# A change to a kernel

A Trainium2 kernel in Tile. Each change is traced through the code before it is run; then its result is given, and at the end why.

## The inputs

The reference program's inputs, by name, type and shape:

~~~text
x: float32 [128, 128, 256]
adj: float32 [128, 128, 128]
L0_gnn_w_se: float32 [3, 256]
L0_gnn_b_se: float32 [3]
L0_gnn_conv1_w: float32 [256, 256, 1]
L0_gnn_bn1_g: float32 [256]
L0_gnn_bn1_b: float32 [256]
L0_gnn_bn1_m: float32 [256]
L0_gnn_bn1_v: float32 [256]
L0_gnn_conv2_w: float32 [256, 256, 17]
L0_gnn_bn2_g: float32 [256]
L0_gnn_bn2_b: float32 [256]
L0_gnn_bn2_m: float32 [256]
L0_gnn_bn2_v: float32 [256]
L0_gnn_w_msg: float32 [256, 256]
L0_gnn_b_msg: float32 [256]
L0_gnn_w_ih: float32 [768, 512]
L0_gnn_b_ih: float32 [768]
L0_gnn_w_hh: float32 [768, 256]
L0_gnn_b_hh: float32 [768]
L1_gnn_W1: float32 [5, 256, 512]
L1_gnn_b1: float32 [5, 512]
L1_gnn_W2: float32 [5, 512, 256]
L1_gnn_b2: float32 [5, 256]
L1_gnn_fusion_w: float32 [5]
~~~

## The kernel

This version passes the check below.

~~~python
from contextlib import ExitStack
import concourse.bass as bass
import concourse.tile as tile
from concourse import mybir
from concourse.masks import make_identity
from concourse._compat import with_exitstack
F32 = mybir.dt.float32
AF = mybir.ActivationFunctionType
ALU = mybir.AluOpType
AX = mybir.AxisListType
P = 128
EPS = 1e-5
KW = 17
PAD = 8
BB = 4
PART = 16
NN = 25
HID = 512
GROUPS = [
    (25, 4, [(0, 25)]),
    (9, 8, [(0, 9)]),
    (7, 16, [(0, 1), (9, 6)]),
    (6, 16, [(6, 3), (12, 3)]),
    (6, 16, [(3, 3), (9, 3)]),
]
V_BN1, V_BN2, V_IH, V_HH, V_B1, V_B2 = 0, 8, 16, 22, 28, 48
NV = 58
STOP = object()
@with_exitstack
def gnn_kernel(ctx: ExitStack, tc: tile.TileContext, io, out: bass.AP):
    nc = tc.nc
    x, adjT = io["x"], io["adjT"]
    B, N, D = x.shape
    C = D // P
    NBLK = B // BB
    T = BB * N
    cst = ctx.enter_context(tc.tile_pool(name="cst", bufs=1))
    wk = ctx.enter_context(tc.tile_pool(name="wk", bufs=1))
    l1 = ctx.enter_context(tc.tile_pool(name="l1", bufs=2))
    psum = ctx.enter_context(tc.tile_pool(name="psum", bufs=8, space=bass.MemoryType.PSUM))
    def bank():
        return psum.tile([P, 512], F32, tag="bank", name="bank")
    loaded = {}
    def load(i):
        xt = wk.tile([P, BB, D], F32, tag="xt", name="xt", bufs=3)
        nc.sync.dma_start(xt, x[i * BB:(i + 1) * BB].rearrange("b n d -> n b d"))
        at = wk.tile([P, BB, N], F32, tag="at", name="at", bufs=2)
        nc.sync.dma_start(at, adjT[i * BB:(i + 1) * BB].rearrange("b m n -> m b n"))
        loaded[i] = xt, at
    load(0)
    vec = cst.tile([P, NV], F32)
    nc.sync.dma_start(vec, io["vec"])
    wse3 = cst.tile([P, C, 3], F32)
    nc.sync.dma_start(wse3, io["wse"].rearrange("(c p) o -> p c o", p=P))
    bse = cst.tile([67, 1], F32)
    nc.gpsimd.memset(bse, 0.0)
    for r in (0, 32, 64):
        nc.sync.dma_start(bse[r:r + 3, :], io["bse"])
    wc1 = cst.tile([P, C, D], F32)
    nc.sync.dma_start(wc1, io["wc1"].rearrange("(c p) o -> p c o", p=P))
    wc2 = cst.tile([P, C, KW, D], F32)
    wc2_v = io["wc2"].rearrange("(c p) k o -> p c k o", p=P)
    for k0, k1 in ((8, 12), (12, 17), (0, 4), (4, 8)):
        for c in range(C):
            nc.sync.dma_start(wc2[:, c, k0:k1, :], wc2_v[:, c, k0:k1, :])
    wms = cst.tile([P, C, D], F32)
    nc.sync.dma_start(wms, io["wms"].rearrange("(c p) o -> p c o", p=P))
    bms = cst.tile([P, D], F32)
    nc.sync.dma_start(bms, bass.AP(tensor=io["bms"].tensor, offset=io["bms"].offset, ap=[[0, P], [1, D]]))
    wih = cst.tile([P, 2 * C, 3 * D], F32)
    nc.sync.dma_start(wih, io["wih"].rearrange("(c p) o -> p c o", p=P))
    whh = cst.tile([P, C, 3 * D], F32)
    nc.sync.dma_start(whh, io["whh"].rearrange("(c p) o -> p c o", p=P))
    w1 = cst.tile([P, 5, C, HID], F32)
    w2 = cst.tile([P, 5, HID // P, D], F32)
    fw = cst.tile([P, 5], F32)
    nc.sync.dma_start(fw, bass.AP(tensor=io["fw"].tensor, offset=io["fw"].offset, ap=[[0, P], [1, 5]]))
    ident = cst.tile([P, P], F32)
    make_identity(nc, ident)
    mhalf = cst.tile([P, BB], F32)
    nc.gpsimd.memset(mhalf, -0.5)
    wse = cst.tile([P, C, 67], F32)
    nc.gpsimd.memset(wse, 0.0)
    for r in (0, 32, 64):
        nc.vector.tensor_copy(wse[:, :, r:r + 3], wse3)
    lt = cst.tile([67, T], F32)
    rt = cst.tile([67, T], F32)
    nc.gpsimd.memset(lt, 0.0)
    nc.gpsimd.memset(rt, 0.0)
    nc.gpsimd.memset(lt[32:35, :], -1.0)
    nc.gpsimd.memset(rt[64:67, :], -1.0)
    bn = []
    for j, v0 in enumerate((V_BN1, V_BN2)):
        g, b, m, v = (vec[:, v0 + 2 * q:v0 + 2 * q + 2] for q in range(4))
        ve = cst.tile([P, C], F32, name=f"bnve{j}")
        nc.vector.tensor_scalar(ve, v, EPS, None, op0=ALU.add)
        rs = cst.tile([P, C], F32, name=f"bnrs{j}")
        nc.gpsimd.tensor_tensor(rs, ve, mhalf[:, :C], op=ALU.pow)
        sc = cst.tile([P, C], F32, name=f"bnsc{j}")
        nc.vector.tensor_mul(sc, g, rs)
        ms = cst.tile([P, C], F32, name=f"bnms{j}")
        nc.vector.tensor_mul(ms, m, sc)
        sh = cst.tile([P, C], F32, name=f"bnsh{j}")
        nc.vector.tensor_sub(sh, b, ms)
        bn.append((sc, sh))
    (sc1, sh1), (sc2, sh2) = bn
    brz = cst.tile([P, 4], F32)
    nc.vector.tensor_add(brz, vec[:, V_IH:V_IH + 4], vec[:, V_HH:V_HH + 4])
    fmx = cst.tile([P, 1], F32)
    nc.vector.reduce_max(fmx, fw, axis=AX.X)
    fsb = cst.tile([P, 5], F32)
    nc.vector.tensor_scalar(fsb, fw, fmx, None, op0=ALU.subtract)
    fex = cst.tile([P, 5], F32)
    nc.scalar.activation(fex, fsb, AF.Exp)
    fsm = cst.tile([P, 1], F32)
    nc.vector.reduce_sum(fsm, fex, axis=AX.X)
    frc = cst.tile([P, 1], F32)
    nc.vector.reciprocal(frc, fsm)
    nw = cst.tile([P, 5], F32)
    nc.vector.tensor_scalar(nw, fex, frc, None, op0=ALU.mult)
    bmask = {}
    for s, nb, _ in GROUPS:
        if s in bmask:
            continue
        bm = cst.tile([P, nb], F32, name=f"bm{s}")
        nc.gpsimd.memset(bm, 1.0)
        nc.gpsimd.affine_select(out=bm, in_=bm, compare_op=ALU.is_ge, fill=0.0, base=0,
                                pattern=[[-s, nb]], channel_multiplier=1)
        nc.gpsimd.affine_select(out=bm, in_=bm, compare_op=ALU.is_ge, fill=0.0, base=s - 1,
                                pattern=[[s, nb]], channel_multiplier=-1)
        bmask[s] = bm
    def layernorm(dst, src, n):
        st = wk.tile([P, BB, 6], F32, tag="st", name="st", bufs=2)
        mv = wk.tile([P, BB, 2], F32, tag="mv", name="mv", bufs=2)
        for b in range(BB):
            nc.vector.bn_stats(st[:n, b, :], src[:n, b, :])
            nc.vector.bn_aggr(mv[:n, b, :], st[:n, b, :])
        ve = wk.tile([P, BB], F32, tag="ve", name="ve", bufs=2)
        nc.vector.tensor_scalar(ve[:n], mv[:n, :, 1], EPS, None, op0=ALU.add)
        rs = wk.tile([P, BB], F32, tag="rs", name="rs", bufs=2)
        nc.gpsimd.tensor_tensor(rs[:n], ve[:n], mhalf[:n], op=ALU.pow)
        for b in range(BB):
            nc.vector.tensor_scalar(dst[:n, b, :], src[:n, b, :], mv[:n, b, 0:1], rs[:n, b:b + 1],
                                    op0=ALU.subtract, op1=ALU.mult)
    hts, h1s, A_s, xcs, msgs, outs = {}, {}, {}, {}, {}, {}
    def norm_in(i):
        xt, _ = loaded[i]
        ln = wk.tile([P, BB, D], F32, tag="ln", name="ln", bufs=2)
        layernorm(ln, xt, P)
        ht = wk.tile([P, C, T], F32, tag="ht", name="ht", bufs=2)
        for c in range(C):
            ps = bank()
            for b in range(BB):
                nc.tensor.transpose(ps[:, b * N:(b + 1) * N], ln[:, b, c * P:(c + 1) * P], ident)
            if c:
                nc.vector.tensor_scalar(ht[:, c, :], ps, 0.0, None, op0=ALU.max)
            else:
                nc.scalar.activation(ht[:, c, :], ps, AF.Relu)
        hts[i] = ht
    def conv1(i):
        ht = hts[i]
        h1 = wk.tile([P, C, T], F32, tag="h1", name="h1")
        for o in range(C):
            ps = bank()
            for c in range(C):
                nc.tensor.matmul(ps, wc1[:, c, o * P:(o + 1) * P], ht[:, c, :], start=c == 0, stop=c == C - 1)
            nc.scalar.activation(h1[:, o, :], ps, AF.Relu, bias=sh1[:, o:o + 1], scale=sc1[:, o:o + 1])
        h1s[i] = h1
    def conv2(i, between):
        ht = hts[i]
        h1 = h1s.pop(i)
        xc = wk.tile([P, C, T], F32, tag="xc", name="xc")
        taps = [(k, c) for k in [PAD] + [k for k in range(KW) if k != PAD] for c in range(C)]
        for o in range(C):
            ps = bank()
            pv = ps.rearrange("p (b n) -> p b n", b=BB)
            for j, (k, c) in enumerate(taps):
                off = k - PAD
                n0, n1 = max(0, -off), N - max(0, off)
                src = h1[:, c, :].rearrange("p (b n) -> p b n", b=BB)
                nc.tensor.matmul(pv[:, :, n0:n1], wc2[:, c, k, o * P:(o + 1) * P], src[:, :, n0 + off:n1 + off],
                                 start=j == 0, stop=j == len(taps) - 1)
                if j % 8 == 7:
                    between(o, j // 8)
            u = wk.tile([P, T], F32, tag="el", name="u", bufs=6)
            nc.vector.scalar_tensor_tensor(u, ps, sc2[:, o:o + 1], ht[:, o, :], op0=ALU.mult, op1=ALU.add)
            nc.scalar.activation(xc[:, o, :], u, AF.Relu, bias=sh2[:, o:o + 1])
        xcs[i] = xc
    def edge_terms(i):
        ht = hts[i]
        ps = bank()
        for c in range(C):
            nc.tensor.matmul(ps[:67, :], wse[:, c, :], ht[:, c, :], start=c == 0, stop=c == C - 1)
        nc.vector.tensor_scalar(lt[0:3, :], ps[0:3, :], bse[0:3, :], 2.0, op0=ALU.add, op1=ALU.mult)
        nc.vector.tensor_scalar(rt[0:3, :], ps[0:3, :], bse[0:3, :], None, op0=ALU.add)
        nc.scalar.activation(rt[32:35, :], ps[32:35, :], AF.Square, bias=bse[32:35, :])
        nc.scalar.activation(lt[64:67, :], ps[64:67, :], AF.Square, bias=bse[64:67, :])
    def edges(i):
        _, at = loaded[i]
        pd = bank()
        for b in range(BB):
            s = slice(b * N, (b + 1) * N)
            nc.tensor.matmul(pd[:, s], lt[:, s], rt[:, s], start=True, stop=True)
        e = wk.tile([P, BB, N], F32, tag="e", name="e", bufs=2)
        nc.scalar.activation(e.rearrange("p b n -> p (b n)"), pd, AF.Exp)
        nc.vector.tensor_mul(e, e, at)
        A_s[i] = e
    def messages(i):
        ht = hts[i]
        msg = wk.tile([P, BB, D], F32, tag="msg", name="msg")
        for h in range(BB // 2):
            ps = bank()
            pv = ps.rearrange("p (b d) -> p b d", b=2)
            for bb in range(2):
                b = 2 * h + bb
                for c in range(C):
                    nc.tensor.matmul(pv[:, bb, :], ht[:, c, b * N:(b + 1) * N], wms[:, c, :],
                                     start=c == 0, stop=c == C - 1)
            mh = msg[:, 2 * h:2 * h + 2, :]
            nc.vector.tensor_tensor(mh, pv, bms[:, None, :].to_broadcast([P, 2, D]), op=ALU.add)
            nc.scalar.activation(mh, mh, AF.Relu)
        msgs[i] = msg
    def gates(i, between):
        ht, xc, e, msg = hts.pop(i), xcs.pop(i), A_s.pop(i), msgs.pop(i)
        xn = wk.tile([P, C, T], F32, tag="xn", name="xn")
        for c in range(C):
            ps = bank()
            for b in range(BB):
                nc.tensor.matmul(ps[:, b * N:(b + 1) * N], msg[:, b, c * P:(c + 1) * P], e[:, b, :],
                                 start=True, stop=True)
            if c:
                nc.vector.tensor_copy(xn[:, c, :], ps)
            else:
                nc.scalar.copy(xn[:, c, :], ps)
            between()
        hs = [ht[:, c, :] for c in range(C)]
        ins = [xc[:, c, :] for c in range(C)] + [xn[:, c, :] for c in range(C)]
        def product(col, with_in, with_h):
            ps = bank()
            terms = []
            if with_h:
                terms += [(whh[:, c, col:col + P], a) for c, a in enumerate(hs)]
            if with_in:
                terms += [(wih[:, c, col:col + P], a) for c, a in enumerate(ins)]
            for j, (w, a) in enumerate(terms):
                nc.tensor.matmul(ps, w, a, start=j == 0, stop=j == len(terms) - 1)
            between()
            return ps
        phs = [product(2 * D + q * P, False, True) for q in range(C)]
        o = wk.tile([P, C, T], F32, tag="o", name="o")
        for q in range(C):
            ph = phs[q]
            pr = product(q * P, True, True)
            r = wk.tile([P, T], F32, tag="el", name="r", bufs=6)
            nc.scalar.activation(r, pr, AF.Sigmoid, bias=brz[:, q:q + 1])
            pi = product(2 * D + q * P, True, False)
            nc.vector.scalar_tensor_tensor(r, ph, vec[:, V_HH + 4 + q:V_HH + 5 + q], r, op0=ALU.add, op1=ALU.mult)
            nn = wk.tile([P, T], F32, tag="el", name="nn", bufs=6)
            nc.vector.tensor_add(nn, pi, r)
            nc.scalar.activation(nn, nn, AF.Tanh, bias=vec[:, V_IH + 4 + q:V_IH + 5 + q])
            pz = product(D + q * P, True, True)
            z = wk.tile([P, T], F32, tag="el", name="z", bufs=6)
            nc.scalar.activation(z, pz, AF.Sigmoid, bias=brz[:, 2 + q:3 + q])
            nc.vector.tensor_sub(o[:, q, :], ht[:, q, :], nn)
            nc.vector.tensor_mul(o[:, q, :], o[:, q, :], z)
            nc.vector.tensor_add(o[:, q, :], o[:, q, :], nn)
        outs[i] = o
    def back(i, h2, f):
        xt, _ = loaded.pop(i)
        o = outs.pop(i)
        for h in range(BB // 2):
            ps = bank()
            pv = ps.rearrange("p (b d) -> p b d", b=2)
            for bb in range(2):
                b = 2 * h + bb
                for c in range(C):
                    nc.tensor.transpose(pv[:, bb, c * P:(c + 1) * P], o[:, c, b * N:(b + 1) * N], ident)
            nc.vector.tensor_add(xt[:, 2 * h:2 * h + 2, :], pv, xt[:, 2 * h:2 * h + 2, :])
        nc.gpsimd.dma_start(out[i * BB:(i + 1) * BB, NN:, :].rearrange("b n d -> n b d"), xt[NN:, :, :])
        ln = wk.tile([P, BB, D], F32, tag="ln", name="ln2", bufs=2)
        layernorm(ln, xt, NN)
        b0 = (i * BB) % PART
        for src, dst, relu in ((ln, h2, True), (xt, f, False)):
            ps = bank()
            pv = ps[:, :C * BB * NN].rearrange("p (c b n) -> p c b n", c=C, b=BB)
            for c in range(C):
                for b in range(BB):
                    nc.tensor.transpose(pv[:, c, b, :], src[:NN, b, c * P:(c + 1) * P], ident[:NN, :NN])
            if relu:
                nc.scalar.activation(dst[:, :, b0:b0 + BB, :], pv, AF.Relu)
            else:
                nc.vector.tensor_copy(dst[:, :, b0:b0 + BB, :], pv)
    def group_pack(g, part, k, adj, h2, f):
        s, nb, runs = GROUPS[g]
        b0 = k * nb
        n = nb * s
        deg = l1.tile([P, 4], F32, tag="deg", name="deg")
        nc.vector.reduce_sum(deg[:n, 0:1], adj[:n, k, :], axis=AX.X)
        nc.vector.tensor_scalar(deg[:n, 0:1], deg[:n, 0:1], 1.0, None, op0=ALU.add)
        nc.vector.tensor_scalar(deg[:n, 1:2], deg[:n, 0:1], 0.0, None, op0=ALU.is_equal)
        nc.vector.tensor_add(deg[:n, 2:3], deg[:n, 0:1], deg[:n, 1:2])
        nc.gpsimd.tensor_tensor(deg[:n, 3:4], deg[:n, 2:3], mhalf[:n, 0:1], op=ALU.pow)
        dinv = l1.tile([P, 1], F32, tag="dinv", name="dinv")
        nc.vector.tensor_sub(dinv[:n], deg[:n, 3:4], deg[:n, 1:2])
        bd = l1.tile([P, P], F32, tag="bd", name="bd")
        nc.vector.scalar_tensor_tensor(
            bd[:n, :n].rearrange("p (b m) -> p b m", b=nb), adj[:n, k:k + 1, :].to_broadcast([n, nb, s]), dinv[:n],
            bmask[s][:n, :, None].to_broadcast([n, nb, s]), op0=ALU.mult, op1=ALU.mult)
        nc.vector.scalar_tensor_tensor(bd[:n, :n], ident[:n, :n], dinv[:n], bd[:n, :n], op0=ALU.mult, op1=ALU.add)
        pt = bank()
        nc.tensor.transpose(pt[:n, :n], bd[:n, :n], ident[:n, :n])
        nt = l1.tile([P, P], F32, tag="nt", name="nt")
        nc.vector.tensor_scalar(nt[:n, :n], pt[:n, :n], dinv[:n], None, op0=ALU.mult)
        hg = l1.tile([P, C, P], F32, tag="hg", name="hg")
        for c in range(C):
            at = 0
            hv = hg[:, c, :n].rearrange("p (b m) -> p b m", b=nb)
            for r0, rn in runs:
                nc.vector.tensor_copy(hv[:, :, at:at + rn], h2[:, c, b0:b0 + nb, r0:r0 + rn])
                at += rn
        ps = bank()
        for c in range(C):
            nc.tensor.matmul(ps[:n, :], hg[:, c, :n], w1[:, g, c, :], start=c == 0, stop=c == C - 1)
        su = l1.tile([P, HID], F32, tag="su", name="su")
        nc.scalar.copy(su[:n, :], ps[:n, :])
        yield
        ph = bank()
        hh = l1.tile([P, HID // P, P], F32, tag="hh", name="hh")
        pv = ph.rearrange("p (q m) -> p q m", q=HID // P)
        for q in range(HID // P):
            nc.tensor.matmul(pv[:, q, :n], su[:n, q * P:(q + 1) * P], nt[:n, :n], start=True, stop=True)
        for q in range(HID // P):
            b1 = vec[:, V_B1 + 4 * g + q:V_B1 + 4 * g + q + 1]
            nc.vector.tensor_scalar(hh[:, q, :n], pv[:, q, :n], b1, 0.0, op0=ALU.add, op1=ALU.max)
        yield
        ps2 = bank()
        for q in range(HID // P):
            nc.tensor.matmul(ps2[:n, :D], hh[:, q, :n], w2[:, g, q, :], start=q == 0, stop=q == HID // P - 1)
        s2 = l1.tile([P, D], F32, tag="s2", name="s2")
        nc.scalar.copy(s2[:n, :], ps2[:n, :D])
        yield
        po = bank()
        og = l1.tile([P, C, P], F32, tag="og", name="og")
        for c in range(C):
            nc.tensor.matmul(po[:, c * P:c * P + n], s2[:n, c * P:(c + 1) * P], nt[:n, :n], start=True, stop=True)
        for c in range(C):
            b2 = vec[:, V_B2 + 2 * g + c:V_B2 + 2 * g + c + 1]
            nc.scalar.activation(og[:, c, :n], po[:, c * P:c * P + n], AF.Relu, bias=b2)
            at = 0
            ov = og[:, c, :n].rearrange("p (b m) -> p b m", b=nb)
            for r0, rn in runs:
                fv = f[:, c, b0:b0 + nb, r0:r0 + rn]
                nc.vector.scalar_tensor_tensor(fv, ov[:, :, at:at + rn], nw[:, g:g + 1], fv,
                                               op0=ALU.mult, op1=ALU.add)
                at += rn
        yield
    def store_nodes(part, k, f):
        nb = 4
        n = nb * NN
        ps = bank()
        for c in range(C):
            src = f[:, c, k * nb:(k + 1) * nb, :].rearrange("p b m -> p (b m)")
            nc.tensor.transpose(ps[:n, c * P:(c + 1) * P], src, ident)
        fo = l1.tile([P, D], F32, tag="fo", name="fo")
        nc.scalar.copy(fo[:n, :], ps[:n, :D])
        for b in range(nb):
            nc.gpsimd.dma_start(out[part * PART + k * nb + b, :NN, :], fo[b * NN:(b + 1) * NN, :])
        yield
    def layer1(part, h2, f):
        adjs = []
        for g, (s, nb, _) in enumerate(GROUPS):
            npk = PART // nb
            n = nb * s
            a = l1.tile([P, npk, s], F32, tag=f"adj{g}", name=f"adj{g}")
            rows = io[f"adj{g}"][part * PART * s:(part + 1) * PART * s, :]
            nc.sync.dma_start(a[:n], rows.rearrange("(k p) m -> p k m", k=npk))
            adjs.append(a)
        packs = [group_pack(g, part, k, adjs[g], h2, f)
                 for g, (_, nb, _) in enumerate(GROUPS) for k in range(PART // nb)]
        running = []
        while packs or running:
            while packs and len(running) < 2:
                running.append(packs.pop(0))
            for p in list(running):
                if next(p, STOP) is STOP:
                    running.remove(p)
                else:
                    yield
        for k in range(PART // 4):
            yield from store_nodes(part, k, f)
    per = PART // BB
    fill = iter(())
    def step(*_):
        next(fill, None)
    norm_in(0)
    load(1)
    conv1(0)
    h2 = f = None
    for i in range(NBLK):
        edge_terms(i)
        messages(i)
        def amid(o, j):
            if (o, j) == (0, 0):
                edges(i)
            elif (o, j) == (0, 1) and i:
                back(i - 1, h2, f)
            elif (o, j) == (0, 2) and i + 1 < NBLK:
                norm_in(i + 1)
            else:
                step()
        conv2(i, amid)
        if i % per == 0:
            for _ in fill:
                pass
            if i:
                fill = layer1(i // per - 1, h2, f)
            h2 = l1.tile([P, C, PART, NN], F32, tag="h2", name="h2")
            f = l1.tile([P, C, PART, NN], F32, tag="f", name="f")
        if i == 0:
            for g in range(5):
                nc.sync.dma_start(w1[:, g], io["w1"][g].rearrange("(c p) o -> p c o", p=P))
                nc.sync.dma_start(w2[:, g], io["w2"][g].rearrange("(c p) o -> p c o", p=P))
        if i + 1 < NBLK:
            conv1(i + 1)
        if i + 2 < NBLK:
            load(i + 2)
        gates(i, step)
    back(NBLK - 1, h2, f)
    for _ in fill:
        pass
    for _ in layer1(NBLK // per - 1, h2, f):
        pass
def _lay_out(a):
    import numpy as np
    cc = np.ascontiguousarray
    def cols(v):
        return v.reshape(-1, P).T
    w = {k[7:]: v for k, v in a.items() if k.startswith("L0_gnn_")}
    l = {k[7:]: v for k, v in a.items() if k.startswith("L1_gnn_")}
    d = {"x": cc(a["x"]), "adjT": cc(a["adj"].transpose(0, 2, 1))}
    d["vec"] = cc(np.concatenate(
        [cols(w[f"bn{j}_{q}"]) for j in (1, 2) for q in "gbmv"]
        + [cols(w["b_ih"]), cols(w["b_hh"]), cols(l["b1"]), cols(l["b2"])], axis=1))
    d["wse"] = cc(w["w_se"].T)
    d["bse"] = cc(w["b_se"].reshape(3, 1))
    d["wc1"] = cc(w["conv1_w"][:, :, 0].T)
    d["wc2"] = cc(w["conv2_w"].transpose(1, 2, 0))
    d["wms"] = cc(w["w_msg"].T)
    d["bms"] = cc(w["b_msg"])
    d["wih"] = cc(w["w_ih"].T)
    d["whh"] = cc(w["w_hh"].T)
    d["w1"] = cc(l["W1"])
    d["w2"] = cc(l["W2"])
    d["fw"] = cc(l["fusion_w"])
    for g, (s, _, runs) in enumerate(GROUPS):
        idx = [r0 + j for r0, rn in runs for j in range(rn)]
        d[f"adj{g}"] = cc(a["adj"][:, idx][:, :, idx].reshape(-1, s))
    return d
def kernel(**inputs):
    import numpy as np
    import concourse.bacc as bacc
    from concourse.bass_utils import run_bass_kernel_spmd
    data = _lay_out({k: np.asarray(v) for k, v in inputs.items()})
    nc = bacc.Bacc("TRN2", target_bir_lowering=False, num_devices=1)
    arrays, io = {}, {}
    for name, a in data.items():
        arrays[f"in_{name}_dram"] = a
        io[name] = nc.dram_tensor(f"in_{name}_dram", a.shape, mybir.dt.from_np(a.dtype), kind="ExternalInput").ap()
    out = nc.dram_tensor("out_0_dram", data["x"].shape, F32, kind="ExternalOutput").ap()
    with tile.TileContext(nc) as tc:
        gnn_kernel(tc, io, out)
    r = run_bass_kernel_spmd(nc, [arrays], core_ids=[0])
    return r.results[0]["out_0_dram"]
~~~

## The check

Each version is built for the chip and then run in the instruction-level simulator with its race detector on. The run must end, and the outputs must be finite and agree with the reference within bounds. A version can fail by a data race, a semaphore race, a deadlock, NaN or inf, wrong values, a read of memory that it has not written, or a refusal by the build. The simulator fills memory that was never written with NaN and refuses most reads of bytes that still belong to an earlier tile. Tile gives a tile its slot at its first write; tiles of one tag take their slots in the order in which the code first writes them, while other ready work may be reordered; a deadlock over slots is found when the kernel is built.

## Change 1, to the kernel above

~~~diff
--- before.py
+++ after.py
@@ -13,6 +13,11 @@
 KW = 17
 PAD = 8
 BB = 4
+HG = 64
+OUTW = 64
+LW = 80
+NP_ = LW // 2
+NR = 2 * LW - P
 PART = 16
 NN = 25
 HID = 512
@@ -34,20 +39,17 @@
     C = D // P
     NBLK = B // BB
     T = BB * N
+    NBH = HG // BB
+    NH = B // HG
     cst = ctx.enter_context(tc.tile_pool(name="cst", bufs=1))
-    wk = ctx.enter_context(tc.tile_pool(name="wk", bufs=1))
-    l1 = ctx.enter_context(tc.tile_pool(name="l1", bufs=2))
+    dram = ctx.enter_context(tc.tile_pool(name="dram", bufs=1, space=bass.MemoryType.DRAM))
     psum = ctx.enter_context(tc.tile_pool(name="psum", bufs=8, space=bass.MemoryType.PSUM))
     def bank():
         return psum.tile([P, 512], F32, tag="bank", name="bank")
-    loaded = {}
-    def load(i):
-        xt = wk.tile([P, BB, D], F32, tag="xt", name="xt", bufs=3)
-        nc.sync.dma_start(xt, x[i * BB:(i + 1) * BB].rearrange("b n d -> n b d"))
-        at = wk.tile([P, BB, N], F32, tag="at", name="at", bufs=2)
-        nc.sync.dma_start(at, adjT[i * BB:(i + 1) * BB].rearrange("b m n -> m b n"))
-        loaded[i] = xt, at
-    load(0)
+    def row(name, n):
+        return bass.AP(tensor=io[name].tensor, offset=io[name].offset, ap=[[0, P], [1, n]])
+    gt = cst.tile([P, LW], F32)
+    nc.sync.dma_start(gt, io["gt"])
     vec = cst.tile([P, NV], F32)
     nc.sync.dma_start(vec, io["vec"])
     wse3 = cst.tile([P, C, 3], F32)
@@ -56,56 +58,208 @@
     nc.gpsimd.memset(bse, 0.0)
     for r in (0, 32, 64):
         nc.sync.dma_start(bse[r:r + 3, :], io["bse"])
+    fd = cst.tile([P, 2 * LW], F32)
+    nc.sync.dma_start(fd, io["fd"])
+    idm = cst.tile([P, N], F32)
+    nc.sync.dma_start(idm, io["idm"])
+    idr = cst.tile([P, T], F32)
+    nc.sync.dma_start(idr, io["idr"])
     wc1 = cst.tile([P, C, D], F32)
     nc.sync.dma_start(wc1, io["wc1"].rearrange("(c p) o -> p c o", p=P))
-    wc2 = cst.tile([P, C, KW, D], F32)
-    wc2_v = io["wc2"].rearrange("(c p) k o -> p c k o", p=P)
-    for k0, k1 in ((8, 12), (12, 17), (0, 4), (4, 8)):
-        for c in range(C):
-            nc.sync.dma_start(wc2[:, c, k0:k1, :], wc2_v[:, c, k0:k1, :])
-    wms = cst.tile([P, C, D], F32)
-    nc.sync.dma_start(wms, io["wms"].rearrange("(c p) o -> p c o", p=P))
-    bms = cst.tile([P, D], F32)
-    nc.sync.dma_start(bms, bass.AP(tensor=io["bms"].tensor, offset=io["bms"].offset, ap=[[0, P], [1, D]]))
-    wih = cst.tile([P, 2 * C, 3 * D], F32)
-    nc.sync.dma_start(wih, io["wih"].rearrange("(c p) o -> p c o", p=P))
-    whh = cst.tile([P, C, 3 * D], F32)
-    nc.sync.dma_start(whh, io["whh"].rearrange("(c p) o -> p c o", p=P))
-    w1 = cst.tile([P, 5, C, HID], F32)
-    w2 = cst.tile([P, 5, HID // P, D], F32)
-    fw = cst.tile([P, 5], F32)
-    nc.sync.dma_start(fw, bass.AP(tensor=io["fw"].tensor, offset=io["fw"].offset, ap=[[0, P], [1, 5]]))
+    bnr = cst.tile([P, 4, D], F32)
+    for q, v in enumerate("gbmv"):
+        nc.sync.dma_start(bnr[:, q, :], row(f"bn1_{v}", D))
     ident = cst.tile([P, P], F32)
     make_identity(nc, ident)
-    mhalf = cst.tile([P, BB], F32)
+    mhalf = cst.tile([P, D], F32)
     nc.gpsimd.memset(mhalf, -0.5)
+    ve1 = cst.tile([P, D], F32)
+    nc.vector.tensor_scalar(ve1, bnr[:, 3, :], EPS, None, op0=ALU.add)
+    sc1 = cst.tile([P, D], F32)
+    nc.gpsimd.tensor_tensor(sc1, ve1, mhalf, op=ALU.pow)
+    nc.vector.tensor_mul(sc1, sc1, bnr[:, 0, :])
+    sh1 = cst.tile([P, D], F32)
+    nc.vector.tensor_mul(sh1, bnr[:, 2, :], sc1)
+    nc.vector.tensor_sub(sh1, bnr[:, 1, :], sh1)
+    nc.vector.tensor_mul(wc1, wc1, sc1[:, None, :].to_broadcast([P, C, D]))
+    g2, b2, m2, v2 = (vec[:, V_BN2 + 2 * q:V_BN2 + 2 * q + 2] for q in range(4))
+    ve2 = cst.tile([P, C], F32)
+    nc.vector.tensor_scalar(ve2, v2, EPS, None, op0=ALU.add)
+    sc2 = cst.tile([P, C], F32)
+    nc.gpsimd.tensor_tensor(sc2, ve2, mhalf[:, :C], op=ALU.pow)
+    nc.vector.tensor_mul(sc2, sc2, g2)
+    sh2 = cst.tile([P, C], F32)
+    nc.vector.tensor_mul(sh2, m2, sc2)
+    nc.vector.tensor_sub(sh2, b2, sh2)
+    brz = cst.tile([P, 4], F32)
+    nc.vector.tensor_add(brz, vec[:, V_IH:V_IH + 4], vec[:, V_HH:V_HH + 4])
+    wms = cst.tile([P, C, D], F32)
+    bms = cst.tile([P, D], F32)
+    wih = cst.tile([P, 2 * C, 3 * D], F32)
+    whh = cst.tile([P, C, 3 * D], F32)
+    fw = cst.tile([P, 5], F32)
+    lt = cst.tile([67, T], F32)
+    rt = cst.tile([67, T], F32)
     wse = cst.tile([P, C, 67], F32)
+    def layernorm(wk, dst, src, n):
+        st = wk.tile([P, BB, 6], F32, tag="st", name="st", bufs=2)
+        mv = wk.tile([P, BB, 2], F32, tag="mv", name="mv", bufs=2)
+        for b in range(BB):
+            nc.vector.bn_stats(st[:n, b, :], src[:n, b, :])
+            nc.vector.bn_aggr(mv[:n, b, :], st[:n, b, :])
+        ve = wk.tile([P, BB], F32, tag="ve", name="ve", bufs=2)
+        nc.vector.tensor_scalar(ve[:n], mv[:n, :, 1], EPS, None, op0=ALU.add)
+        rs = wk.tile([P, BB], F32, tag="rs", name="rs", bufs=2)
+        nc.gpsimd.tensor_tensor(rs[:n], ve[:n], mhalf[:n, :BB], op=ALU.pow)
+        for b in range(BB):
+            nc.vector.tensor_scalar(dst[:n, b, :], src[:n, b, :], mv[:n, b, 0:1], rs[:n, b:b + 1],
+                                    op0=ALU.subtract, op1=ALU.mult)
+    htd = [dram.tile([P, C, T], F32, tag=f"ht{i}", name=f"htd{i}") for i in range(NBLK)]
+    vd = [dram.tile([P, C, 8, 2, D], F32, tag=f"vd{q}", name=f"vd{q}") for q in range(NP_ // 8)]
+    yd = [dram.tile([HG, 2, LW, D], F32, tag=f"yd{h}", name=f"yd{h}") for h in range(NH)]
+    def weight_spectra(pool, c, half):
+        H = D // 2
+        w2 = pool.tile([P, H // 16, 4, P], F32, tag="w2", name="w2")
+        src = io["w2t"][:, c, half * H:(half + 1) * H, :].rearrange("k (t r j) i -> r k t j i", r=4, j=4)
+        for r in range(4):
+            nc.sync.dma_start(w2[32 * r:32 * r + KW], src[r])
+        sp = pool.tile([P, LW, H], F32, tag="sp", name="sp")
+        for t in range(H // 16):
+            ps = [bank() for _ in range(4)]
+            for j in range(4):
+                for r in range(4):
+                    nc.tensor.matmul(ps[r][:, j * LW:(j + 1) * LW], w2[32 * r:32 * r + KW, t, j, :],
+                                     gt[32 * r:32 * r + KW, :], start=True, stop=True)
+            for r in range(4):
+                o0 = t * 16 + 4 * r
+                dst, s = sp[:, :, o0:o0 + 4], ps[r][:, :4 * LW].rearrange("p (j d) -> p d j", j=4)
+                if r % 2:
+                    nc.vector.tensor_copy(dst, s)
+                else:
+                    nc.scalar.copy(dst, s)
+        for q in range(NP_ // 8):
+            nc.sync.dma_start(vd[q][:, c, :, :, half * H:(half + 1) * H],
+                              sp[:, 16 * q:16 * q + 16, :].rearrange("p (a k) o -> p a k o", k=2))
+    def head(wk, X, i):
+        xt = wk.tile([P, BB, D], F32, tag="xt", name="xt", bufs=3)
+        nc.sync.dma_start(xt, x[i * BB:(i + 1) * BB].rearrange("b n d -> n b d"))
+        ln = wk.tile([P, BB, D], F32, tag="ln", name="ln", bufs=2)
+        layernorm(wk, ln, xt, P)
+        ht = wk.tile([P, C, T], F32, tag="ht", name="ht", bufs=3)
+        for c in range(C):
+            ps = bank()
+            for b in range(BB):
+                nc.tensor.transpose(ps[:, b * N:(b + 1) * N], ln[:, b, c * P:(c + 1) * P], ident)
+            nc.scalar.activation(ht[:, c, :], ps, AF.Relu)
+        nc.sync.dma_start(htd[i], ht)
+        h1 = wk.tile([P, BB, D], F32, tag="h1", name="h1", bufs=2)
+        for h in range(BB // 2):
+            ps = bank()
+            pv = ps.rearrange("p (b d) -> p b d", b=2)
+            for bb in range(2):
+                b = 2 * h + bb
+                for c in range(C):
+                    nc.tensor.matmul(pv[:, bb, :], ht[:, c, b * N:(b + 1) * N], wc1[:, c, :],
+                                     start=c == 0, stop=c == C - 1)
+            hv = h1[:, 2 * h:2 * h + 2, :]
+            nc.vector.tensor_tensor(hv, pv, sh1[:, None, :].to_broadcast([P, 2, D]), op=ALU.add)
+            nc.scalar.activation(hv, hv, AF.Relu)
+        g0 = (i * BB) % HG
+        for c in range(C):
+            xv = X[:, c].rearrange("p a k (w g) -> p (a k) w g", w=2)
+            for h in range(BB // 2):
+                ps = bank()
+                for bb in range(2):
+                    nc.tensor.matmul(ps[:, bb * 2 * LW:(bb + 1) * 2 * LW], h1[:, 2 * h + bb, c * P:(c + 1) * P], fd,
+                                     start=True, stop=True)
+                s = ps[:, :4 * LW].rearrange("p (g w d) -> p d w g", g=2, w=2)
+                dst = xv[:, :, :, g0 + 2 * h:g0 + 2 * h + 2]
+                for w in range(2):
+                    if h:
+                        nc.vector.tensor_copy(dst[:, :, w], s[:, :, w])
+                    else:
+                        nc.scalar.copy(dst[:, :, w], s[:, :, w])
+    def spectral(bp, X, h):
+        for p0 in range(0, NP_, 4):
+            ys = bp.tile([P, 4, 2, D], F32, tag="ys", name="ys", bufs=2)
+            for p in range(p0, p0 + 4):
+                if p % 2 == 0:
+                    v = bp.tile([P, C, 2, 2, D], F32, tag="v", name="v", bufs=2)
+                    nc.sync.dma_start(v, vd[p // 8][:, :, p % 8:p % 8 + 2])
+                vr, vi = v[:, :, p % 2, 0, :], v[:, :, p % 2, 1, :]
+                a, d = X[:, :, p, 0, :], X[:, :, p, 1, :]
+                y = ys[:, p - p0]
+                ps = bank()
+                if p == 0:
+                    for k, (u, w) in enumerate(((a, vr), (d, vi))):
+                        for c in range(C):
+                            nc.tensor.matmul(ps[:, k * D:(k + 1) * D], u[:, c], w[:, c], start=c == 0, stop=c == C - 1)
+                    nc.scalar.copy(y.rearrange("p k o -> p (k o)"), ps)
+                    continue
+                s = bp.tile([P, C, P], F32, tag="s", name="s", bufs=2)
+                nc.vector.scalar_tensor_tensor(s, a, -2.0, d, op0=ALU.mult, op1=ALU.subtract)
+                vs = bp.tile([P, C, D], F32, tag="vs", name="vs", bufs=2)
+                nc.gpsimd.tensor_tensor(vs, vr, vi, op=ALU.add)
+                p1 = bank()
+                for c in range(C):
+                    nc.tensor.matmul(p1[:, :D], a[:, c], vs[:, c], start=c == 0, stop=c == C - 1)
+                k1 = bp.tile([P, D], F32, tag="k1", name="k1", bufs=2)
+                nc.scalar.copy(k1, p1[:, :D])
+                for k, (u, w) in enumerate(((s, vi), (d, vr))):
+                    for c in range(C):
+                        nc.tensor.matmul(ps[:, k * D:(k + 1) * D], u[:, c], w[:, c], start=c == 0, stop=c == C - 1)
+                nc.vector.tensor_tensor(y, ps.rearrange("p (k o) -> p k o", k=2),
+                                        k1[:, None, :].to_broadcast([P, 2, D]), op=ALU.add)
+            for w in range(2):
+                nc.sync.dma_start(yd[h][:, w, 2 * p0:2 * p0 + 8, :].rearrange("g d o -> g (d o)"),
+                                  ys[w * HG:(w + 1) * HG].rearrange("p a k o -> p (a k o)"))
+    with ExitStack() as es:
+        wp = es.enter_context(tc.tile_pool(name="wp", bufs=2))
+        for c in range(C):
+            for half in range(2):
+                weight_spectra(wp, c, half)
+    nc.sync.dma_start(wms, io["wms"].rearrange("(c p) o -> p c o", p=P))
+    nc.sync.dma_start(bms, row("bms", D))
+    nc.sync.dma_start(fw, row("fw", 5))
+    nc.sync.dma_start(wih, io["wih"].rearrange("(c p) o -> p c o", p=P))
+    nc.sync.dma_start(whh, io["whh"].rearrange("(c p) o -> p c o", p=P))
+    with ExitStack() as es:
+        xp = es.enter_context(tc.tile_pool(name="xp", bufs=1))
+        hk = es.enter_context(tc.tile_pool(name="hk", bufs=1))
+        bp = es.enter_context(tc.tile_pool(name="bp", bufs=1))
+        X = xp.tile([P, C, NP_, 2, P], F32)
+        for h in range(NH):
+            for i in range(h * NBH, (h + 1) * NBH):
+                head(hk, X, i)
+            spectral(bp, X, h)
+    wk = ctx.enter_context(tc.tile_pool(name="wk", bufs=1))
+    l1 = ctx.enter_context(tc.tile_pool(name="l1", bufs=2))
+    loaded, hts = {}, {}
+    def load(i):
+        h, g0 = divmod(i * BB, HG)
+        ht = wk.tile([P, C, T], F32, tag="ht", name="ht", bufs=3)
+        nc.sync.dma_start(ht, htd[i])
+        at = wk.tile([P, BB, N], F32, tag="at", name="at", bufs=2)
+        nc.sync.dma_start(at, adjT[i * BB:(i + 1) * BB].rearrange("b m n -> m b n"))
+        y = yd[h].rearrange("g w d o -> g (w d) o")[g0:g0 + BB]
+        ym = wk.tile([P, BB, D], F32, tag="ym", name="ym", bufs=2)
+        nc.sync.dma_start(ym, y[:, :P, :].rearrange("g r o -> r g o"))
+        yr = wk.tile([P, D], F32, tag="yr", name="yr", bufs=2)
+        for b in range(BB):
+            nc.sync.dma_start(yr[b * NR:(b + 1) * NR, :], y[b, P:, :])
+        xt = wk.tile([P, BB, D], F32, tag="xt", name="xt", bufs=3)
+        nc.sync.dma_start(xt, x[i * BB:(i + 1) * BB].rearrange("b n d -> n b d"))
+        loaded[i] = xt, at, ym, yr
+        hts[i] = ht
+    w1 = l1.tile([P, 5, C, HID], F32, bufs=1)
+    w2 = l1.tile([P, 5, HID // P, D], F32, bufs=1)
     nc.gpsimd.memset(wse, 0.0)
     for r in (0, 32, 64):
         nc.vector.tensor_copy(wse[:, :, r:r + 3], wse3)
-    lt = cst.tile([67, T], F32)
-    rt = cst.tile([67, T], F32)
     nc.gpsimd.memset(lt, 0.0)
     nc.gpsimd.memset(rt, 0.0)
     nc.gpsimd.memset(lt[32:35, :], -1.0)
     nc.gpsimd.memset(rt[64:67, :], -1.0)
-    bn = []
-    for j, v0 in enumerate((V_BN1, V_BN2)):
-        g, b, m, v = (vec[:, v0 + 2 * q:v0 + 2 * q + 2] for q in range(4))
-        ve = cst.tile([P, C], F32, name=f"bnve{j}")
-        nc.vector.tensor_scalar(ve, v, EPS, None, op0=ALU.add)
-        rs = cst.tile([P, C], F32, name=f"bnrs{j}")
-        nc.gpsimd.tensor_tensor(rs, ve, mhalf[:, :C], op=ALU.pow)
-        sc = cst.tile([P, C], F32, name=f"bnsc{j}")
-        nc.vector.tensor_mul(sc, g, rs)
-        ms = cst.tile([P, C], F32, name=f"bnms{j}")
-        nc.vector.tensor_mul(ms, m, sc)
-        sh = cst.tile([P, C], F32, name=f"bnsh{j}")
-        nc.vector.tensor_sub(sh, b, ms)
-        bn.append((sc, sh))
-    (sc1, sh1), (sc2, sh2) = bn
-    brz = cst.tile([P, 4], F32)
-    nc.vector.tensor_add(brz, vec[:, V_IH:V_IH + 4], vec[:, V_HH:V_HH + 4])
     fmx = cst.tile([P, 1], F32)
     nc.vector.reduce_max(fmx, fw, axis=AX.X)
     fsb = cst.tile([P, 5], F32)
@@ -129,62 +283,21 @@
         nc.gpsimd.affine_select(out=bm, in_=bm, compare_op=ALU.is_ge, fill=0.0, base=s - 1,
                                 pattern=[[s, nb]], channel_multiplier=-1)
         bmask[s] = bm
-    def layernorm(dst, src, n):
-        st = wk.tile([P, BB, 6], F32, tag="st", name="st", bufs=2)
-        mv = wk.tile([P, BB, 2], F32, tag="mv", name="mv", bufs=2)
-        for b in range(BB):
-            nc.vector.bn_stats(st[:n, b, :], src[:n, b, :])
-            nc.vector.bn_aggr(mv[:n, b, :], st[:n, b, :])
-        ve = wk.tile([P, BB], F32, tag="ve", name="ve", bufs=2)
-        nc.vector.tensor_scalar(ve[:n], mv[:n, :, 1], EPS, None, op0=ALU.add)
-        rs = wk.tile([P, BB], F32, tag="rs", name="rs", bufs=2)
-        nc.gpsimd.tensor_tensor(rs[:n], ve[:n], mhalf[:n], op=ALU.pow)
-        for b in range(BB):
-            nc.vector.tensor_scalar(dst[:n, b, :], src[:n, b, :], mv[:n, b, 0:1], rs[:n, b:b + 1],
-                                    op0=ALU.subtract, op1=ALU.mult)
-    hts, h1s, A_s, xcs, msgs, outs = {}, {}, {}, {}, {}, {}
-    def norm_in(i):
-        xt, _ = loaded[i]
-        ln = wk.tile([P, BB, D], F32, tag="ln", name="ln", bufs=2)
-        layernorm(ln, xt, P)
-        ht = wk.tile([P, C, T], F32, tag="ht", name="ht", bufs=2)
-        for c in range(C):
-            ps = bank()
+    A_s, xcs, msgs, outs = {}, {}, {}, {}
+    def conv_out(i):
+        ht = hts[i]
+        _, _, ym, yr = loaded[i]
+        xc = wk.tile([P, C, T], F32, tag="xc", name="xc", bufs=2)
+        for o in range(C):
+            ps = bank()
+            nc.tensor.matmul(ps, yr[:, o * P:(o + 1) * P], idr, start=True, stop=False)
             for b in range(BB):
-                nc.tensor.transpose(ps[:, b * N:(b + 1) * N], ln[:, b, c * P:(c + 1) * P], ident)
-            if c:
-                nc.vector.tensor_scalar(ht[:, c, :], ps, 0.0, None, op0=ALU.max)
-            else:
-                nc.scalar.activation(ht[:, c, :], ps, AF.Relu)
-        hts[i] = ht
-    def conv1(i):
-        ht = hts[i]
-        h1 = wk.tile([P, C, T], F32, tag="h1", name="h1")
-        for o in range(C):
-            ps = bank()
-            for c in range(C):
-                nc.tensor.matmul(ps, wc1[:, c, o * P:(o + 1) * P], ht[:, c, :], start=c == 0, stop=c == C - 1)
-            nc.scalar.activation(h1[:, o, :], ps, AF.Relu, bias=sh1[:, o:o + 1], scale=sc1[:, o:o + 1])
-        h1s[i] = h1
-    def conv2(i, between):
-        ht = hts[i]
-        h1 = h1s.pop(i)
-        xc = wk.tile([P, C, T], F32, tag="xc", name="xc")
-        taps = [(k, c) for k in [PAD] + [k for k in range(KW) if k != PAD] for c in range(C)]
-        for o in range(C):
-            ps = bank()
-            pv = ps.rearrange("p (b n) -> p b n", b=BB)
-            for j, (k, c) in enumerate(taps):
-                off = k - PAD
-                n0, n1 = max(0, -off), N - max(0, off)
-                src = h1[:, c, :].rearrange("p (b n) -> p b n", b=BB)
-                nc.tensor.matmul(pv[:, :, n0:n1], wc2[:, c, k, o * P:(o + 1) * P], src[:, :, n0 + off:n1 + off],
-                                 start=j == 0, stop=j == len(taps) - 1)
-                if j % 8 == 7:
-                    between(o, j // 8)
+                nc.tensor.matmul(ps[:, b * N:(b + 1) * N], ym[:, b, o * P:(o + 1) * P], idm,
+                                 start=False, stop=b == BB - 1)
             u = wk.tile([P, T], F32, tag="el", name="u", bufs=6)
             nc.vector.scalar_tensor_tensor(u, ps, sc2[:, o:o + 1], ht[:, o, :], op0=ALU.mult, op1=ALU.add)
             nc.scalar.activation(xc[:, o, :], u, AF.Relu, bias=sh2[:, o:o + 1])
+            yield
         xcs[i] = xc
     def edge_terms(i):
         ht = hts[i]
@@ -196,7 +309,7 @@
         nc.scalar.activation(rt[32:35, :], ps[32:35, :], AF.Square, bias=bse[32:35, :])
         nc.scalar.activation(lt[64:67, :], ps[64:67, :], AF.Square, bias=bse[64:67, :])
     def edges(i):
-        _, at = loaded[i]
+        _, at, _, _ = loaded[i]
         pd = bank()
         for b in range(BB):
             s = slice(b * N, (b + 1) * N)
@@ -207,7 +320,7 @@
         A_s[i] = e
     def messages(i):
         ht = hts[i]
-        msg = wk.tile([P, BB, D], F32, tag="msg", name="msg")
+        msg = wk.tile([P, BB, D], F32, tag="msg", name="msg", bufs=2)
         for h in range(BB // 2):
             ps = bank()
             pv = ps.rearrange("p (b d) -> p b d", b=2)
@@ -266,7 +379,7 @@
             nc.vector.tensor_add(o[:, q, :], o[:, q, :], nn)
         outs[i] = o
     def back(i, h2, f):
-        xt, _ = loaded.pop(i)
+        xt, _, _, _ = loaded.pop(i)
         o = outs.pop(i)
         for h in range(BB // 2):
             ps = bank()
@@ -277,8 +390,8 @@
                     nc.tensor.transpose(pv[:, bb, c * P:(c + 1) * P], o[:, c, b * N:(b + 1) * N], ident)
             nc.vector.tensor_add(xt[:, 2 * h:2 * h + 2, :], pv, xt[:, 2 * h:2 * h + 2, :])
         nc.gpsimd.dma_start(out[i * BB:(i + 1) * BB, NN:, :].rearrange("b n d -> n b d"), xt[NN:, :, :])
-        ln = wk.tile([P, BB, D], F32, tag="ln", name="ln2", bufs=2)
-        layernorm(ln, xt, NN)
+        ln = wk.tile([P, BB, D], F32, tag="ln2", name="ln2", bufs=1)
+        layernorm(wk, ln, xt, NN)
         b0 = (i * BB) % PART
         for src, dst, relu in ((ln, h2, True), (xt, f, False)):
             ps = bank()
@@ -389,47 +502,89 @@
         for k in range(PART // 4):
             yield from store_nodes(part, k, f)
     per = PART // BB
-    fill = iter(())
-    def step(*_):
-        next(fill, None)
-    norm_in(0)
+    parts = {}
+    def before_gates(i):
+        edge_terms(i)
+        yield
+        messages(i)
+        yield
+        edges(i)
+        yield
+        yield from conv_out(i)
+    def after_gates(i):
+        if i % per == 0:
+            parts[i // per] = (l1.tile([P, C, PART, NN], F32, tag="h2", name="h2"),
+                               l1.tile([P, C, PART, NN], F32, tag="f", name="f"))
+        back(i, *parts[i // per])
+        yield
+    load(0)
     load(1)
-    conv1(0)
-    h2 = f = None
+    for _ in before_gates(0):
+        pass
+    for g in range(5):
+        nc.sync.dma_start(w1[:, g], io["w1"][g].rearrange("(c p) o -> p c o", p=P))
+        nc.sync.dma_start(w2[:, g], io["w2"][g].rearrange("(c p) o -> p c o", p=P))
+    layer1s = []
     for i in range(NBLK):
-        edge_terms(i)
-        messages(i)
-        def amid(o, j):
-            if (o, j) == (0, 0):
-                edges(i)
-            elif (o, j) == (0, 1) and i:
-                back(i - 1, h2, f)
-            elif (o, j) == (0, 2) and i + 1 < NBLK:
-                norm_in(i + 1)
-            else:
-                step()
-        conv2(i, amid)
-        if i % per == 0:
-            for _ in fill:
-                pass
-            if i:
-                fill = layer1(i // per - 1, h2, f)
-            h2 = l1.tile([P, C, PART, NN], F32, tag="h2", name="h2")
-            f = l1.tile([P, C, PART, NN], F32, tag="f", name="f")
-        if i == 0:
-            for g in range(5):
-                nc.sync.dma_start(w1[:, g], io["w1"][g].rearrange("(c p) o -> p c o", p=P))
-                nc.sync.dma_start(w2[:, g], io["w2"][g].rearrange("(c p) o -> p c o", p=P))
+        first = []
         if i + 1 < NBLK:
-            conv1(i + 1)
+            first.append(before_gates(i + 1))
+        if i:
+            first.append(after_gates(i - 1))
+        def step():
+            while first:
+                if next(first[0], STOP) is STOP:
+                    first.pop(0)
+                else:
+                    return
+            while layer1s:
+                if next(layer1s[0], STOP) is STOP:
+                    layer1s.pop(0)
+                else:
+                    return
         if i + 2 < NBLK:
             load(i + 2)
         gates(i, step)
-    back(NBLK - 1, h2, f)
-    for _ in fill:
+        while first:
+            step()
+        if i and i % per == 0:
+            layer1s.append(layer1(i // per - 1, *parts[i // per - 1]))
+    for _ in after_gates(NBLK - 1):
         pass
-    for _ in layer1(NBLK // per - 1, h2, f):
-        pass
+    layer1s.append(layer1(NBLK // per - 1, *parts[NBLK // per - 1]))
+    while layer1s:
+        step()
+def _spectral_constants():
+    import numpy as np
+    f = np.arange(1, NP_)
+    def rows(t):
+        t = np.asarray(t)
+        c = np.cos(2 * np.pi * np.outer(np.arange(NP_ + 1), t) / LW)
+        s = np.sin(2 * np.pi * np.outer(np.arange(NP_ + 1), t) / LW)
+        return c, s
+    gt = np.zeros((P, NP_, 2))
+    fd = np.zeros((P, 2, NP_, 2))
+    inv = np.zeros((2, NP_, 2, P))
+    c, s = rows(np.arange(KW))
+    for r in range(4):
+        k = slice(32 * r, 32 * r + KW)
+        gt[k, 0, 0], gt[k, 0, 1] = c[0], c[NP_]
+        gt[k, 1:, 0], gt[k, 1:, 1] = c[f].T, s[f].T
+    for w in range(2):
+        n0, n1 = max(0, w * OUTW - PAD), min(P, w * OUTW + OUTW + PAD)
+        c, s = rows(np.arange(n0, n1) - (w * OUTW - PAD))
+        fd[n0:n1, w, 0, 0], fd[n0:n1, w, 0, 1] = c[0], c[NP_]
+        fd[n0:n1, w, 1:, 0], fd[n0:n1, w, 1:, 1] = c[f].T, (-s[f] - c[f]).T
+        c, s = rows(np.arange(OUTW))
+        n = slice(w * OUTW, (w + 1) * OUTW)
+        inv[w, 0, 0, n], inv[w, 0, 1, n] = c[0] / LW, c[NP_] / LW
+        inv[w, 1:, 0, n], inv[w, 1:, 1, n] = 2 * c[f] / LW, -2 * s[f] / LW
+    inv = inv.reshape(2 * LW, P)
+    idr = np.zeros((BB, NR, BB, P))
+    for b in range(BB):
+        idr[b, :, b] = inv[P:]
+    d = {"gt": gt.reshape(P, LW), "fd": fd.reshape(P, 2 * LW), "idm": inv[:P], "idr": idr.reshape(P, BB * P)}
+    return {k: np.ascontiguousarray(v, dtype=np.float32) for k, v in d.items()}
 def _lay_out(a):
     import numpy as np
     cc = np.ascontiguousarray
@@ -444,7 +599,10 @@
     d["wse"] = cc(w["w_se"].T)
     d["bse"] = cc(w["b_se"].reshape(3, 1))
     d["wc1"] = cc(w["conv1_w"][:, :, 0].T)
-    d["wc2"] = cc(w["conv2_w"].transpose(1, 2, 0))
+    d["w2t"] = cc(w["conv2_w"].reshape(2 * P, -1, P, KW).transpose(3, 1, 0, 2))
+    for q in "gbmv":
+        d[f"bn1_{q}"] = cc(w[f"bn1_{q}"])
+    d.update(_spectral_constants())
     d["wms"] = cc(w["w_msg"].T)
     d["bms"] = cc(w["b_msg"])
     d["wih"] = cc(w["w_ih"].T)
~~~

### Trace

1. The diff, in order.
   - Constants: `HG`, `OUTW`, `LW=80`, `NP_=40`, `NR=32`.
   - Pools: a DRAM pool is added; `wk` and `l1` open later; `load` moves.
   - Constant tiles `gt`, `fd`, `idm`, `idr`, `bnr`; BN1 is folded into `wc1` and `sh1`.
   - New `weight_spectra` (pool `wp`), `head` (`hk`, `X`) and `spectral` (`bp`), which store to `htd`, `vd` and `yd`.
   - `conv_out` replaces `conv1`/`conv2`; tuples in `loaded` grow to four; `ln2` gets its own tag with one slot.
   - The main loop now uses `first`, `layer1s` and `parts`. The loop that drained `fill` is gone.
   - Host constants and `w2t` are added.

2. Does SBUF hold it? `cst`, with each tile padded to 32 bytes, comes to 41280 B.
   - In the middle phase `X` is 2·40·2·128·4 = 81920, `hk` is 12288+384+8192+12288+8192 = 41344, and `bp` is 16384+16384+2048+4096+2048 = 40960. The sum is 205504, against about 208 KiB = 212992.
   - `wp` is 2·(16384+40960) = 114688, which is smaller than the middle phase.
   - In the last phase `wk` is 84352 and `l1` 73536, which with `cst` gives 199168. Space closes.

3. Are the weight spectra legal? `w2[32 * r:32 * r + KW, t, j, :]` has K=17 at partitions 0, 32, 64 and 96, and `gt` sits on the same rows. Different row tiles must not share a bank, as the Trainium skill's PSUM page states. Each r writes its own `ps[r]`, columns 0 to 319 of 512. Partitions 17 to 31 of each quadrant are never written and never read. Closed.

4. Is the transform right? Window w holds inputs from 64w−8 on, so output n' needs local samples n'..n'+16, at most 79. There is no wrap in 80 points.
   - `fd` gives a = Xr and d = Xi−Xr. `s` is −2a−d = −Xr−Xi, and `k1` = Xr(Vr+Vi).
   - Then s·Vi+k1 = XrVr−XiVi and d·Vr+k1 = XiVr+XrVi, with V the conjugate spectrum, as a correlation needs.
   - p=0 carries DC and Nyquist as two reals. The inverse weights 1/80, 2cos/80 and −2sin/80 match. Values close.

5. Does `conv_out` accumulate properly? The `idr` matmul opens all 512 columns with `start=True`, and four `idm` matmuls add onto 128-column slices with `start=False`. `yr` fills 4·32 = 128 partitions and `ym` 128 rows; both are written by `load`. Closed.

6. Is `xt` with three slots enough? `load(i + 2)` precedes `gates(i)`, in which `back(i-1)` now runs, so xt(i+2) waits for a reader later in the code. `back(i-1)` needs nothing from xt(i+2), and other ready work may pass. Alone, this is only a delay.

7. Does the filler work keep up? `gates` calls its callback 2 (xn) + 2 (`phs`) + 6 (three products for each q) = 10 times.
   - `before_gates` yields 3+2 = 5 times and `after_gates` once, so steps 1 to 6 go to `first`. Steps 7 to 10 reach `layer1s`: four per block, 16 per part.
   - A layer1 yields 4 times for each of 4+2+1+1+1 = 9 packs, plus 4 for `store_nodes`: 40.
   - The old code gave 5+10 = 15 per block, about 60 per part, and had `for _ in fill: pass` before new `h2`/`f` tiles. Both are gone.

8. What follows for `h2` and `f`, two slots each? `NH = B // HG` needs B of at least 64, so NBLK is at least 16 and part 2 exists.
   - layer1(0) is queued after gates(4). Gates 5 to 8 emit 16 of its yields.
   - In step 6 of gates(9), `back(8)` first writes the third `h2` and `f`. Their slots belong to part 0 until layer1(0) has made its last reads of `h2` and its `store_nodes` reads of `f`, 24 yields later in the code.

9. Can the remaining layer1(0) work simply overtake? It needs PSUM tiles of the one tag `bank`, with 8 slots, and tiles of a tag are first written in code order.
   - `back(8)` has transposed into two banks, which only the blocked writes `dst[:, :, b0:b0 + BB, :]` to `h2` and `f` can free. Two banks are held.
   - `back(9)` in gates(10) writes the same part-2 tiles: four held. `back(10)` in gates(11): six held.
   - By then layer1(0) has had 4+4 further yields, plus four at the end of gates(11): 28 of 40.

10. Does gates(12) get through on two free banks? Its `phs` list takes two banks and keeps them, since `ph` is read only with `r`, made from `pr`. `product(q * P, True, True)` needs a third bank, and none is free. `ph` cannot be released without `pr`. The steps that would finish layer1(0) come after these banks in the tag's order. The work emitted in gates(11) after `back(10)` may already be as tight, which only moves the point earlier.

11. Is any release independent of this? xt(8) is also held by the blocked copy to `f`, so xt(11) waits too, which adds to the cycle. Nothing else frees a bank: `h2` waits for layer1(0), layer1(0) for banks, and the banks for `h2`.

12. Forecast: space, row tiling, the spectral arithmetic and the DRAM hand-offs close. The cycle between the two `h2`/`f` slots and the eight banks follows from code order on every schedule, and the build should find it as a deadlock before any value is computed.

Verdict before the run: it deadlocks (chance of passing: 7 in 100).

### Result

The version deadlocked.

~~~text
DeadlockException: Deadlock detected!
Tile adj0_12304 (needed by I-12305, InstDMACopy from kernel.py::489) is waiting for a slot of tag 'adj0' (without tag= or offset=, a tile's tag is its name) of pool 'l1' (bufs=2); all of that tag's slots are held by adj0_10636, adj0_8200.
Tile adj1_12306 (needed by I-12307, InstDMACopy from kernel.py::489) is waiting for a slot of tag 'adj1' (without tag= or offset=, a tile's tag is its name) of pool 'l1' (bufs=2); all of that tag's slots are held by adj1_10638, adj1_8202.
Tile f_6682 (needed by I-6734, InstTensorCopy from kernel.py::405) is waiting for a slot of tag 'f' (without tag= or offset=, a tile's tag is its name) of pool 'l1' (bufs=2); all of that tag's slots are held by f_4924, f_5702.
Tile adj2_12308 (needed by I-12309, InstDMACopy from kernel.py::489) is waiting for a slot of tag 'adj2' (without tag= or offset=, a tile's tag is its name) of pool 'l1' (bufs=2); all of that tag's slots are held by adj2_10640, adj2_8204.
Tile adj3_12310 (needed by I-12311, InstDMACopy from kernel.py::489) is waiting for a slot of tag 'adj3' (without tag= or offset=, a tile's tag is its name) of pool 'l1' (bufs=2); all of that tag's slots are held by adj3_10642, adj3_8206.
Tile adj4_12312 (needed by I-12313, InstDMACopy from kernel.py::489) is waiting for a slot of tag 'adj4' (without tag= or offset=, a tile's tag is its name) of pool 'l1' (bufs=2); all of that tag's slots are held by adj4_10644, adj4_8208.
Tile ym_8045 (needed by I-8046, InstDMACopy from kernel.py::246) is waiting for a slot of tag 'ym' (without tag= or offset=, a tile's tag is its name) of pool 'wk' (bufs=2); all of that tag's slots are held by ym_7567, ym_7815.
Tile yr_8047 (needed by I-8048, InstDMACopy from kernel.py::249) is waiting for a slot of tag 'yr' (without tag= or offset=, a tile's tag is its name) of pool 'wk' (bufs=2); all of that tag's slots are held by yr_7569, yr_7817.
[cut]
~~~

## Trying a fix

Steps 7 to 10 found this: in code order f_6682 is part 2's `f`, and f_4924 and f_5702 belong to parts 0 and 1. The adj, ym and yr lines likely follow from the stall; the message is cut. The older layer1 must be emitted in full before `back(8)`.

~~~diff
--- before.py
+++ after.py
@@ -549,4 +549,6 @@
             step()
         if i and i % per == 0:
+            while layer1s:
+                step()
             layer1s.append(layer1(i // per - 1, *parts[i // per - 1]))
     for _ in after_gates(NBLK - 1):
~~~

After gates(8), `first` is empty, so the new loop emits the remaining 24 yields of layer1(0) before layer1(1) is queued and before `back(8)` writes part 2; each later part repeats this. No bank is held across a layer1 yield, and no tile is added. The remaining risk is a fault the build never reached: the late xt(i+2), or a value in the spectral path. Chance of passing: 86 in 100.

The patched version passed the check.

The patched version passed, so the build orders it and the values agree within bounds; it was not run on a chip. The drain cures the fault and gives up spreading 24 of 40 yields over later gates. "Steps 7 to 10 found this" is too wide: step 9's "six held" does not last, and step 10's stall at `pr` does not hold. The forecast's fear over xt(i+2) did not come true. No other printed place needs the drain.

## Why change 1 failed

Tiles of a tag are first written in code order, and a slot stays held until its tile's last use. `f` of part 0 is last read by `store_nodes`, yields 37 to 40 of layer1(0), and at four yields a block those are emitted in gates(14), after `back(8)` has asked for the slot in gates(9).

Each blocked copy to `f` keeps a PSUM bank. Likely, by recount from the code, backs 8 to 11 keep one each and `back(12)`, the first of part 3, keeps two, since part 3's `h2` waits as well. The two `ph` of gates(14) make eight, and the banks for `store_nodes` come later in the tag's order.

Before the change, `for _ in fill: pass` finished the older layer1 before new `h2` and `f` tiles were made. The patched loop restores that order ahead of the queueing.

On a chip. The build stops while the instructions are being ordered, so no program exists and nothing reaches a chip.

The trace in hindsight. Steps 7 and 8 decided it: 4 yields a block against 40, and two slots.

Step 9's "which only the blocked writes ... can free", and so its "six held", do not last. The last `h2` reads, the `hg` copies of the ninth pack, come before its first yield and wait on none of the held `f` slots, so part 2's `h2` gets its slot and backs 8 to 10 keep one bank each.

Step 10's "gates(12)" is likely gates(14). There the bank asked for next after `phs` is that of `conv_out`, which the second product's `between()` emits, not that of `pr`.

Step 11's "xt(8) is also held by the blocked copy to `f`" is false: that copy reads PSUM, while the transposes read `xt`. Its closing cycle through `h2` falls with step 9's; the cycle runs through `f`.

The failing run did not test the spectral values; the patched version's pass bears out step 12's forecast that they and the space close.

To carry over. When a change replaces a forced drain with filler steps, count the filler's yields per block against its total, and look for a write of a rotating tile that is emitted before the last read that frees its slot. Such a write deadlocks where that read, or work it depends on, needs something that the waiting work holds, here the PSUM banks. Where neither that read nor any work it depends on has to wait for the waiting work, it only waits, as `xt` of `load(i + 2)` does for `back(i - 1)`.
